# A change to a kernel

A Trainium2 kernel in raw Bass for eight cores. Each change is traced through the code before it is run; then its result is given, and at the end why.

## The inputs

From the reference program:

~~~python
kernel_name = 'mk_adaln_d1_jaxref_1024_270b5f'
~~~

The reference program's inputs, by name, type and shape, before any split over the cores:

~~~text
L0_attn_hidden_states: float32 [8, 2048, 1024]
L0_attn_Wq: float32 [1024, 1024]
L0_attn_Wk: float32 [1024, 1024]
L0_attn_Wv: float32 [1024, 1024]
L0_attn_conv_q: float32 [1024, 4]
L0_attn_conv_k: float32 [1024, 4]
L0_attn_conv_v: float32 [1024, 4]
L0_attn_Wb: float32 [1024, 4]
L0_attn_fir_short: float32 [4, 256, 3]
L0_attn_fir_long: float32 [4, 256, 31]
L0_attn_Wg: float32 [1024, 4]
L0_attn_bg: float32 [4]
L0_attn_Wl: float32 [1024, 12]
L0_attn_bl: float32 [12]
L0_attn_log_temp: float32 [4]
L0_attn_rms_w: float32 [256]
L0_attn_Wo: float32 [1024, 1024]
L0_ffn_weight: float32 [1024, 1024]
L0_ffn_aux_weight1: float32 [1024, 1024]
L0_ffn_aux_weight2: float32 [1024, 1024]
L0_ffn_bias: float32 [1024]
L0_c: float32 [8, 1024]
L0_wmod: float32 [1024, 6144]
~~~

## The kernel

This version passes the check below. Parts that the changes do not touch are left out, as marked.

~~~python
import numpy as np
import ml_dtypes
from collections import namedtuple
from contextlib import ExitStack
import concourse.bass as bass
import concourse.mybir as mybir
from concourse.bass_utils import run_bass_kernel_spmd
F32 = mybir.dt.float32
BF16 = mybir.dt.bfloat16
AF = mybir.ActivationFunctionType
ALU = mybir.AluOpType
AXL = mybir.AxisListType
BF = ml_dtypes.bfloat16
L = 2048
D = 1024
H = 4
NC = 16
NBLK = 8
NOF = 4
KINDS = ("k", "q", "v")
CB = dict(eye=0, md=128, ui=256, fa=384, fb=512, f64=640, ia=768, ic=896, one=1024, ones3=1028,
          ml=1156, mb=1284, ist=1412)
CB_W = 1444
CF = dict(mhalf=0, ebase=8, one=14)
CF_W = 16
# ... lines 26 to 93 left out
def _prep_core_inputs(ins, bidx, consts):
# ... lines 95 to 117 left out
    m["small"] = np.concatenate(
        [np.tile(b20, (128, 2)), np.tile(g("L0_attn_log_temp"), (128, 1)),
         col8(np.tile(g("L0_attn_rms_w"), 4))], axis=1)
# ... lines 121 to 124 left out
Need = namedtuple("Need", "key")
Step = namedtuple("Step", "opts after ring nbanks first sem land")
class Queue:
    def __init__(self, name, sem):
        self.name = name
        self.sem = sem
        self.count = 0
        self.at = 0.0
        self.passed = {}
class Slots:
    def __init__(self, bufs):
        self.free = [(0.0, i, b, None) for i, b in enumerate(bufs)]
        self.n = len(bufs)
    def give(self, buf, tok):
        self.n += 1
        self.free.append((tok.at, self.n, buf, tok))
        self.free.sort(key=lambda s: s[:2])
    def ready(self, n):
        return self.free[n - 1][0] if len(self.free) >= n else None
    def take(self, n):
        got, self.free = self.free[:n], self.free[n:]
        return got
class Share:
    def __init__(self, pool, cap):
        self.pool = pool
        self.cap = cap
    def give(self, buf, tok):
        self.cap += 1
        self.pool.give(buf, tok)
    def ready(self, n):
        return self.pool.ready(n) if n <= self.cap else None
    def take(self, n):
        self.cap -= n
        return self.pool.take(n)
class Program:
    HOP = 120.0
    PIPE = 160.0
    SLACK = 150.0
    def __init__(self, queues, target, e):
        self.q = queues
        self.target = target
        self.e = e
        self.board = {}
        self.dma_at = 0.0
        self.values = {}
    def post(self, *key_tok):
        assert key_tok[:-1] not in self.board, key_tok[:-1]
        self.board[key_tok[:-1]] = key_tok[-1]
    def start_of(self, step, name):
        q = self.q[name]
        t = q.at
        for tok in step.after:
            t = max(t, tok.at + self.HOP)
        if step.ring is not None:
            t = max(t, step.ring.ready(step.nbanks) + self.HOP)
        return t
# ... lines 181 to 183 left out
        after = list(step.after)
        banks = None
# ... lines 186 to 264 left out
def mmw(n):
    return max(56.0, 4.0 + 0.43 * n)
def build_nc():
    nc = bass.Bass("TRN2", target_bir_lowering=False)
    din = {}
    def dram(name, shape, dt=F32, kind="ExternalInput"):
        din[name] = nc.dram_tensor(name, shape, dt, kind=kind).ap()
        return din[name]
# ... lines 273 to 293 left out
    with stack:
        def sb(name, cols, dt=BF16, parts=128, on=stack):
            return on.enter_context(nc.sbuf_tensor(name, [parts, cols], dt))
        def sem(name):
            return stack.enter_context(nc.semaphore(name))
        eng_sem = {n: sem("s_" + n) for n in ("tensor", "vector", "scalar", "gpsimd", "sync")}
        def st(eng, after, emits, work, first=0.0, ring=None, nbanks=1):
            return Step({eng: (emits, work)}, [t for t in after if t is not None], ring, nbanks, first, None, 0.0)
        def either(after, vec, vwork, act, awork, first=0.0):
            return Step({"vector": (vec, vwork), "scalar": (act, awork)},
                        [t for t in after if t is not None], None, 1, first, None, 0.0)
        def dma(eng, sm, after, emits, nbytes, first=0.0):
            return Step({eng: (emits, 60.0 if eng == "sync" else 600.0)}, [t for t in after if t is not None],
                        None, 1, first, sm, nbytes / 330.0)
        def evac(after, out, src, n, first=0.0):
            return either(after, [lambda e: e.tensor_copy(out, src)], 160 + 1.04 * n,
                          [lambda e: e.copy(out, src)], 155 + 0.84 * n, first)
# ... lines 311 to 320 left out
        modc = sb("modc", 32, F32)
# ... lines 322 to 331 left out
        kst = [sb("kst%d" % i, 2048) for i in range(2)]
        C = lambda name, n=128: cb[:, CB[name]:CB[name] + n]
        eye = C("eye")
        one11 = cf[0:1, CF["one"]:CF["one"] + 1]
        pro = ExitStack()
        with pro:
            P_ = lambda name, cols, dt=BF16, parts=128: sb(name, cols, dt, parts, pro)
# ... lines 339 to 357 left out
        E = sb("E", 1024)
        NN = sb("NN", 1024)
        Tst = [sb("Tst%d" % i, 512) for i in range(2)]
        gt = [sb("gt%d" % i, 192, F32) for i in range(2)]
        S = sb("S", 2048)
        ktm = sb("ktm", 1024)
        att = sb("att", 512)
        Xb = sb("X", 1024)
# ... lines 366 to 372 left out
        with pa:
            A = lambda name, cols, dt=BF16, parts=128: sb(name, cols, dt, parts, pa)
            wv_sb = A("wv_sb", 8192)
            cdiag = A("cdiag", 96 * 128)
            xs = [A("xs%d" % i, 1024, F32) for i in range(2)]
            xn = [A("xn%d" % i, 1024) for i in range(2)]
            lnst = [A("lnst%d" % i, 34, F32) for i in range(2)]
            hb = [A("h%d" % i, 2048) for i in range(2)]
            zb = {k: A("z_" + k, 8 * 260) for k in KINDS}
        pc_ = ExitStack()
        with pc_:
            B = lambda name, cols, dt=BF16, parts=128: sb(name, cols, dt, parts, pc_)
            gb_rep = B("gb_rep", 1024, F32)
            xf = [B("xf%d" % i, 1024, F32) for i in range(4)]
            ofm = [B("ofm%d" % i, 1024) for i in range(NOF)]
            xn2 = [B("xn2_%d" % i, 1024) for i in range(2)]
            h2 = [B("h2_%d" % i, 1024) for i in range(2)]
            th = [B("th%d" % i, 1024, F32) for i in range(2)]
            bst = [B("bst%d" % i, 40, F32) for i in range(2)]
            brow3 = B("brow3", 1024, BF16, 3)
        dn = [stack.enter_context(nc.psum_tensor("ps%d" % i, [128, 512], F32)) for i in range(8)]
        block = stack.enter_context(nc.Block())
        s_c = sem("s_consts")
        s_fl = sem("s_fir")
        s_pool = {n: sem("s_" + n) for n in ("wbgl", "w2a", "w2b", "w1a", "w1b", "w3a", "w3b", "sa", "ca",
                                             "wk0", "wk1", "wq0", "wq1", "wv0", "wv1", "wo")}
        s_x = [sem("s_x%d" % i) for i in range(2)]
        s_o = sem("s_o")
        s_rd = sem("s_rd")
        s_bf = sem("s_bf")
        s_rep = sem("s_rep")
        s_w = sem("s_w123")
        s_mst = sem("s_mst")
        s_of = [sem("s_of%d" % i) for i in range(NOF)]
        s_xf = [sem("s_xf%d" % i) for i in range(4)]
        s_out = [sem("s_out%d" % i) for i in range(4)]
        s_row = [sem("s_row%d" % i) for i in range(2)]
        s_wl = sem("s_wl")
        def bview(bank):
            return bank.bitcast(BF16)
        def weave(target, handle):
            queues = {n: Queue(n, s) for n, s in eng_sem.items()}
            prog = Program(queues, target, handle)
            post = prog.post
            banks = Slots([d[:, :] for d in dn])
            ring = Share(banks, 8)
            ring_v = Share(banks, 2)
            ring_x = Share(banks, 2)
            ring_l = Share(banks, 1)
            ring_i = Share(banks, 3)
            ring_p = Share(banks, 2)
# ... lines 424 to 430 left out
            def loads():
                tok = yield dma("sync", s_c, [], [
                    lambda e: e.dma_start(cb[:], din["cb"][:, :]),
                    lambda e: e.dma_start(cf[:], din["cf"][:, :]),
                    lambda e: e.dma_start(small[:], din["small"][:, :]),
                    lambda e: e.dma_start(convw[:], din["convw"][:, :]),
                    lambda e: e.dma_start(ccol[:], din["ccol"][:, :]),
                ], 5e5, 1e6)
                post("consts", tok)
                flight = [None, None]
                def load(n, out, src, nb, after=()):
                    t = yield dma("gpsimd", s_pool[n], list(after) + [flight[0]],
                                  [lambda e: e.dma_start(out, src)], nb, 1e5)
                    flight[:] = [flight[1], t]
                    return t
# ... lines 446 to 515 left out
            def row_of(v, half, src, tok, after_row):
                c = yield Need(("cfm",))
                mm = yield st("tensor", [tok, c], lambda b: [
                    (lambda e, g=g: e.matmul(b[0:1, :], cfm[:, g:g + 1], src(g), start=(g == 0), stop=(g == 7)))
                    for g in range(8)], 8 * mmw(512), ring=ring)
                post("row_mm", v, half, mm)
                row = rowb[:, 0:512]
                ev = yield evac([mm] + after_row, row, mm.banks[0][0:1, :], 512)
                ring.give(mm.banks[0], ev)
                return row, ev
            def col_of(v, half, row, ev, plus):
                mm = yield st("tensor", [ev], lambda b: [
                    (lambda e, i=i: e.matmul(b[:, i:i + 1], row[0:1, 128 * i:128 * (i + 1)], one11, start=True, stop=True))
                    for i in range(4)], 500, ring=ring)
                o = 8 * v + 4 * half
                e2 = yield st("vector", [mm], [lambda e, b=mm.banks[0]: e.tensor_scalar(
                    modc[:, o:o + 4], b[:, 0:4], plus, None, ALU.add)], 160)
                ring.give(mm.banks[0], e2)
                return mm, e2
            def mod_front():
                free = []
                for v, name in ((0, "sa"), (1, "ca")):
                    tok = yield Need((name,))
                    src = (wq_sb, wv_sb)[v]
                    for half in range(2):
                        row, ev = yield from row_of(v, half, lambda g: src[:, 1024 * g + 512 * half:1024 * g + 512 * half + 512],
                                                    tok, free)
                        mm, e2 = yield from col_of(v, half, row, ev, float(v))
                        free = [mm]
                        post("mod", v, half, e2)
                post("rowfree", mm)
# ... lines 547 to 591 left out
            def w123():
                last = []
                ws = {("w2", 0): ("w2a",), ("w2", 1): ("w2b",), ("w1", 0): ("w1a",), ("w1", 1): ("w1b",)}
                for half, e0 in ((0, 0), (1, 0), (0, 4), (1, 4)):
                    a = yield Need(ws[("w2", e0 // 4)])
                    b_ = yield Need(ws[("w1", half)])
                    for eb_ in range(e0, e0 + 4):
                        mm = yield st("tensor", [a, b_], lambda b, eb_=eb_, half=half: [
                            (lambda e, g=g: e.matmul(
                                b[:, :], w2_sb[:, 1024 * g + 128 * eb_:1024 * g + 128 * (eb_ + 1)],
                                w1t_sb[:, 1024 * g + 512 * half:1024 * g + 512 * half + 512],
                                start=(g == 0), stop=(g == 7))) for g in range(8)], 8 * mmw(512), -600, ring=ring)
                        ev = yield evac([mm], w12t[:, 1024 * eb_ + 512 * half:1024 * eb_ + 512 * half + 512], mm.banks[0], 512)
                        ring.give(mm.banks[0], ev)
                        last.append(ev)
                outs = []
                for half in range(2):
                    t3 = yield Need(("w3a",) if half == 0 else ("w3b",))
                    for cblk in range(8):
                        mm = yield st("tensor", [t3] + last, lambda b, cblk=cblk, half=half: [
                            (lambda e, g=g: e.matmul(
                                b[:, :], w12t[:, 1024 * g + 128 * cblk:1024 * g + 128 * (cblk + 1)],
                                w3_sb[:, 1024 * g + 512 * half:1024 * g + 512 * half + 512],
                                start=(g == 0), stop=(g == 7))) for g in range(8)], 8 * mmw(512), -600, ring=ring)
                        ev = yield evac([mm], w2_sb[:, 1024 * cblk + 512 * half:1024 * cblk + 512 * half + 512], mm.banks[0], 512)
                        ring.give(mm.banks[0], ev)
                        outs.append(ev)
                t = yield dma("sync", s_w, outs, [lambda e: e.dma_start(w123_d[:, :], w2_sb[:])], 2e6)
                post("w123_mm", mm)
                post("w123_done", t)
            def ln():
                for b in range(NBLK):
                    app = []
                    for i in range(2):
                        n = 2 * b + i
                        fr = prog.board.get(("x_used", n - 2))
                        ld = yield dma("sync", s_x[i], [fr], [lambda e, n=n, i=i: e.dma_start(xs[i][:], x_r[n, :, :])], 5e5)
                        app.append(ld)
                    s = lnst[b % 2]
                    toks = []
                    for i in range(2):
                        t = yield st("vector", [app[i]] + ([prog.board[("ln_app", b - 2)]] if b >= 2 else []), [
                            (lambda e, i=i, hf=hf: e.bn_stats(s[:, 12 * i + 6 * hf:12 * i + 6 * hf + 6],
                                                              xs[i][:, 512 * hf:512 * (hf + 1)])) for hf in range(2)], 1350)
                        toks.append(t)
                    t = yield st("vector", toks, [
                        (lambda e, i=i: e.bn_aggr(s[:, 24 + 2 * i:26 + 2 * i], s[:, 12 * i:12 * i + 12])) for i in range(2)], 340)
                    t = yield st("vector", [t], [lambda e: e.tensor_scalar(
                        s[:, 28:30], s[:, 25:29:2], 1e-5, None, ALU.add)], 160)
                    t = yield st("gpsimd", [t], [lambda e: e.tensor_tensor(
                        s[:, 30:32], s[:, 28:30], cf[:, 0:2], ALU.pow)], 600)
                    tn = yield st("vector", [t], [lambda e: e.scalar_tensor_tensor(
                        s[:, 32:34], s[:, 24:28:2], -1.0, s[:, 30:32], ALU.mult, ALU.mult)], 160)
                    trd = [prog.board.get(("xn_used", b - 1))]
                    if b >= 1:
                        trd = [(yield Need(("xn_used", b - 1)))]
                    ap = []
                    for i in range(2):
                        u = yield either([t, tn] + trd, [lambda e, i=i: e.tensor_scalar(
                            xn[i][:], xs[i][:], s[:, 24 + 2 * i:25 + 2 * i], s[:, 30 + i:31 + i], ALU.subtract, ALU.mult)], 830,
                            [lambda e, i=i: e.activation(xn[i][:], xs[i][:], AF.Identity, bias=s[:, 32 + i:33 + i],
                                                         scale=s[:, 30 + i:31 + i])], 1240)
                        post("x_used", 2 * b + i, u)
                        ap.append(u)
                    post("ln_app", b, ap[1])
                    mods = []
                    for v in range(2):
                        for half in range(2):
                            mods.append((yield Need(("mod", v, half))))
                    hfree = []
                    if b >= 2:
                        for k in KINDS:
                            hfree.append((yield Need(("proj_mm", k, b - 2))))
                        hfree.append((yield Need(("bgl_mm", b - 2))))
                    hv = hb[b % 2]
                    evs = []
                    for q4 in range(2):
                        mm = yield st("tensor", ap, lambda bk, q4=q4: [
                            (lambda e, g=g, i=i: e.transpose(
                                bview(bk)[:, 256 * (g % 4) + 128 * i:256 * (g % 4) + 128 * (i + 1)],
                                xn[i][:, 128 * g:128 * (g + 1)], eye))
                            for g in range(4 * q4, 4 * q4 + 4) for i in range(2)], 8 * mmw(128), 500, ring=ring)
                        bk = mm.banks[0]
                        sl = [(g, hv[:, 256 * g:256 * (g + 1)], bview(bk)[:, 256 * (g % 4):256 * (g % 4 + 1)],
                               modc[:, 8 + g:9 + g], modc[:, g:g + 1]) for g in range(4 * q4, 4 * q4 + 4)]
                        ev = yield either(
                            [mm] + mods + hfree,
                            [(lambda e, o=o, s_=s_, a=a, c=c: e.tensor_scalar(o, s_, a, c, ALU.mult, ALU.add))
                             for _, o, s_, a, c in sl], 4 * 405,
                            [(lambda e, o=o, s_=s_, a=a, c=c: e.activation(o, s_, AF.Identity, bias=c, scale=a))
                             for _, o, s_, a, c in sl], 4 * 550, 300)
                        ring.give(bk, ev)
                        evs.append(ev)
                    post("xn_used", b, mm)
                    post("h", b, evs)
            wsb = {"k": wk_sb, "q": wq_sb, "v": wv_sb}
            def proj():
                for b in range(NBLK):
                    hv = hb[b % 2]
                    h_ok = yield Need(("h", b))
                    for k in KINDS:
                        wt = wsb[k]
                        zv = zb[k][:].rearrange("p (m t) -> p m t", m=8)
                        for p in range(4):
                            w_ok = yield Need(("w" + k, p // 2))
                            zfree = []
                            if b > 0:
                                zfree = [(yield Need(("conv_mm", k, b - 1))), (yield Need(("z_head", k, b)))]
                            bk = None
                            for i in range(2):
                                for g4 in (0, 4):
                                    part = lambda bk: [
                                        (lambda e, g=g: e.matmul(
                                            bk[:, 256 * i:256 * (i + 1)],
                                            wt[:, 2048 * p + 256 * g + 128 * i:2048 * p + 256 * g + 128 * (i + 1)],
                                            hv[:, 256 * g:256 * (g + 1)], start=(g == 0), stop=(g == 7)))
                                        for g in range(g4, g4 + 4)]
                                    if bk is None:
                                        mm = yield st("tensor", h_ok + [w_ok], part, 4 * mmw(256), -300, ring=ring_p)
                                        bk = mm.banks[0]
                                    else:
                                        mm = yield st("tensor", h_ok + [w_ok], part(bk), 4 * mmw(256), -300)
                            ev = yield evac([mm] + zfree, zv[:, 2 * p:2 * p + 2, 4:260],
                                            bk.rearrange("p (m t) -> p m t", m=2), 512, 200)
                            ring_p.give(bk, ev)
                            post("z", k, b, p, ev)
                        post("proj_mm", k, b, mm)
            def conv():
                for b in range(NBLK):
                    for ki, k in enumerate(KINDS):
                        zv = zb[k][:].rearrange("p (m t) -> p m t", m=8)
# ... lines 723 to 878 left out
                def spread(j, src, after):
                    t = yield st("vector", after, [lambda e: e.tensor_tensor(
                        E[:, 512 * j:512 * (j + 1)].rearrange("p (h b t) -> p h b t", h=4, b=4),
                        src.unsqueeze(2).broadcast_to([128, 4, 4, 32]), mb, ALU.mult)], 425, 800)
                    return t
# ... lines 884 to 1038 left out
            def spectra():
                flt = yield Need(("filters",))
                for n in range(NC):
# ... lines 1042 to 1044 left out
                    for nm, mat, fw, dst, src in (("a", "fa", 0, y1, vt), ("b", "fb", 1, y2, vt), ("c", "f64", 2, yc, eb)):
                        fwt = (fwa, fwb, fwc)[fw]
                        sofs = vts if nm != "c" else [(yield Need(("e_ok", n)))]
                        for half in range(2):
                            fwk = yield Need(("fw", fw, half))
                            mm = yield st("tensor", sofs, lambda bk, half=half, src=src, mat=mat: [lambda e: e.matmul(
                                bk[:, :], C(mat), src[:, 512 * half:512 * (half + 1)], start=True, stop=True)],
                                mmw(512), ring=ring_x)
                            post("xf_mm", n, nm, half, (mm, [fwk] + yfree, dst, fwt))
# ... lines 1054 to 1056 left out
            def products():
                for n in range(NC):
                    ys = {}
                    for nm in "abc":
                        for half in range(2):
                            mm, after, dst, fwt = yield Need(("xf_mm", n, nm, half))
                            bk = mm.banks[0]
                            t = yield st("vector", [mm] + after, [lambda e: e.tensor_tensor(
                                dst[:, 512 * half:512 * (half + 1)], bk, fwt[:, 512 * half:512 * (half + 1)], ALU.mult)], 690)
                            ring_x.give(bk, t)
                            ys[nm, half] = t
                    post("ys", n, ys)
            def longs():
                for n in range(NC):
# ... lines 1071 to 1074 left out
                    for half in range(2):
# ... lines 1076 to 1082 left out
                        t = yield st("vector", [mm] + sm, [
                            (lambda e, h=h, bk=bk: e.scalar_tensor_tensor(
                                mos[n % 2][:, 256 * h:256 * (h + 1)], bk[:, 256 * (h % 2):256 * (h % 2 + 1)],
                                ex[:, c, h, 2:3], m01[h][:], ALU.mult, ALU.add)) for h in (2 * half, 2 * half + 1)], 960)
                        ring_l.give(bk, t)
                        post("mfin", n, 2 * half, t)
                        post("mfin", n, 2 * half + 1, t)
                        mfs.append(t)
                    post("l_mm", n, mm)
                    post("vmix", n, mfs[-1])
                    post("m", n, mfs)
            def bfront():
                for n in range(NC):
                    b, c = divmod(n, 2)
                    kv = lambda m: kst[b % 2][:, 1024 * c + 128 * m:1024 * c + 128 * (m + 1)]
                    qv = lambda m: qst[b % 2][:, 1024 * c + 128 * m:1024 * c + 128 * (m + 1)]
                    fk = yield Need(("fm", "k", b))
                    mm = yield st("tensor", [fk], lambda tb: [
                        (lambda e, m=m: e.transpose(bview(tb)[:, 128 * m:128 * (m + 1)], kv(m), eye))
                        for m in range(8)], 8 * mmw(128), -100, ring=ring)
                    post("kt_mm", n, mm)
                    tb = mm.banks[0]
                    fr = [(yield Need(("su_mm", n - 1)))] if n >= 1 else [(yield Need(("w123_done",)))]
                    t = yield either([mm] + fr, [lambda e: e.tensor_copy(ktm[:], bview(tb))], 691,
                                     [lambda e: e.copy(ktm[:], bview(tb))], 1000)
                    ring.give(tb, t)
                    post("ktm", n, t)
                    fq = yield Need(("fm", "q", b))
                    mm = yield st("tensor", [fk, fq], lambda bk: [
                        (lambda e, h=h, d=d: e.matmul(bk[:, 128 * h:128 * (h + 1)], kv(2 * h + d), qv(2 * h + d),
                                                      start=(d == 0), stop=(d == 1)))
                        for h in range(4) for d in range(2)], 8 * mmw(128), -100, ring=ring)
                    post("att_mm", n, mm)
                    bk = mm.banks[0]
                    fr = [(yield Need(("o_mm", n - 1)))] if n >= 1 else []
                    t = yield st("vector", [mm] + fr, [lambda e: e.tensor_tensor(
                        att[:].rearrange("p (h t) -> p h t", h=4), bk.rearrange("p (h t) -> p h t", h=4),
                        C("ui").unsqueeze(1).broadcast_to([128, 4, 128]), ALU.mult)], 690)
                    ring.give(bk, t)
                    post("att", n, t)
            def recur():
                s_ok = []
                su = None
                for n in range(NC):
                    b, c = divmod(n, 2)
                    kv = lambda m: kst[b % 2][:, 1024 * c + 128 * m:1024 * c + 128 * (m + 1)]
                    qv = lambda m: qst[b % 2][:, 1024 * c + 128 * m:1024 * c + 128 * (m + 1)]
                    fk = yield Need(("fm", "k", b))
                    vb = yield Need(("vb_ok", n))
                    T_ok = yield Need(("T", n))
                    xts = []
                    if n > 0:
                        for p in range(2):
                            mm = yield st("tensor", [fk] + s_ok, lambda bk, p=p: [
                                (lambda e, h=h, d=d: e.matmul(
                                    bk[:, 256 * (h % 2):256 * (h % 2 + 1)], kv(2 * h + d),
                                    S[:, 512 * h + 256 * d:512 * h + 256 * (d + 1)], start=(d == 0), stop=(d == 1)))
                                for h in (2 * p, 2 * p + 1) for d in range(2)], 4 * mmw(256), 1500, ring=ring_r)
                            bk = mm.banks[0]
                            t = yield st("vector", [mm, vb, ymm], [
                                (lambda e, h=h, bk=bk: e.scalar_tensor_tensor(
                                    Xb[:, 256 * h:256 * (h + 1)], bk[:, 256 * (h % 2):256 * (h % 2 + 1)],
                                    nbt[:, 4 * n + h:4 * n + h + 1], vbs[n % 2][:, 256 * h:256 * (h + 1)],
                                    ALU.mult, ALU.add)) for h in (2 * p, 2 * p + 1)], 960, 1500)
                            ring_r.give(bk, t)
                            xts.append(t)
                        post("ks_mm", n, mm)
                        post("x_tok", n, xts[1])
                        X = Xb
                        fq = yield Need(("fm", "q", b))
                        qs = yield st("tensor", [fq] + s_ok, lambda b0, b1: [
                            (lambda e, h=h, d=d, bk=(b0, b1)[h // 2]: e.matmul(
                                bk[:, 256 * (h % 2):256 * (h % 2 + 1)], qv(2 * h + d),
                                S[:, 512 * h + 256 * d:512 * h + 256 * (d + 1)], start=(h % 2 == 0 and d == 0),
                                stop=False, skip_group_check=True))
                            for h in range(4) for d in range(2)], 8 * mmw(256), 1000, ring=ring_q, nbanks=2)
                        post("qs_mm", n, qs)
                    else:
                        xts = [vb, vb]
                        X = vbs[0]
# ... lines 1163 to 1228 left out
            def norm_of_outputs():
                obn = ob[:].bitcast(BF16)
                last = []
                for n in range(NC):
# ... lines 1233 to 1237 left out
                    t = yield st("vector", [t], [lambda e: e.tensor_scalar(
                        ost[:, 4:8], ost[:, 0:4], 256e-5, None, ALU.add)], 160, 300)
                    t = yield st("gpsimd", [t], [lambda e: e.tensor_tensor(ost[:, 8:12], ost[:, 4:8], cf[:, 0:4], ALU.pow)],
                                 1015, 600)
                    t = yield st("scalar", [t], [lambda e: e.mul(obn[:, 0:256], ob[:, 0:256], ost[:, 8:9])], 506, 100)
                    for hs in ((1,), (2, 3)):
                        t = yield either([t], [(lambda e, h=h: e.tensor_scalar(
                            obn[:, 256 * h:256 * (h + 1)], ob[:, 256 * h:256 * (h + 1)], ost[:, 8 + h:9 + h], None, ALU.mult))
                            for h in hs], 500 * len(hs),
                            [(lambda e, h=h: e.mul(obn[:, 256 * h:256 * (h + 1)], ob[:, 256 * h:256 * (h + 1)],
                                                   ost[:, 8 + h:9 + h])) for h in hs], 506 * len(hs), 100)
                    last = [t]
                    t = yield dma("sync", s_o, [t], [lambda e: e.dma_start(o_d[n, :, :], obn[:, 0:1024])], 2.5e5)
                    post("o_sp", n, t)
            def next_weights():
                rest = []
                for v in (2, 4, 3, 5):
                    for i in range(4):
                        rest.append((yield Need(("mrest", v, i))))
                rp = yield dma("sync", s_rep, rest, [
                    lambda e: e.dma_start(ga_rep, row_d[0:1, :].broadcast_to([128, 1024]))], 5e5)
                post("ga", rp)
                kd = yield Need(("proj_mm", "k", NBLK - 1))
                wo_ok = yield dma("gpsimd", s_pool["wo"], [kd], [lambda e: e.dma_start(wk_sb[:], din["wo"][:, :])], 4e6)
                for g in range(8):
                    t = yield st("vector", [wo_ok, rp], [lambda e: e.scalar_tensor_tensor(
                        wk_sb[:, 1024 * g:1024 * (g + 1)], wk_sb[:, 1024 * g:1024 * (g + 1)], rmsw16[:, g:g + 1],
                        ga_rep, ALU.mult, ALU.mult)], 1220)
                post("wo_f", t)
            def next_product():
                qd = yield Need(("proj_mm", "q", NBLK - 1))
                wd = yield Need(("w123_done",))
                w_ok = yield dma("sync", s_wl, [qd, wd], [lambda e: e.dma_start(wq_sb[:], w123_d[:, :])], 2e6)
                rest = []
                for v in (2, 4, 3, 5):
                    for i in range(4):
                        rest.append((yield Need(("mrest", v, i))))
                xu = [(yield Need(("x_used", 2 * NBLK - 2))), (yield Need(("x_used", 2 * NBLK - 1)))]
                late = []
                for key in [("conv_mm", "k", NBLK - 1), ("xn_used", NBLK - 1), ("proj_mm", "v", NBLK - 2), ("bgl_mm", NBLK - 2)]:
                    late.append((yield Need(key)))
                biasf = zb["k"][0:1, 0:2048].bitcast(F32)
                brow, brow2 = xs[0][0:1, :], xs[1][0:1, :]
                bh = [hb[0][0:1, 0:1024], hb[0][0:1, 1024:2048], xn[0][0:1, :]]
                bl = yield dma("sync", s_bf, late, [lambda e: e.dma_start(biasf, din["biasf"][:, :])], 4e3)
                toks = []
                for half in range(2):
                    mm = yield st("tensor", [w_ok] + rest, lambda bk, half=half: [
                        (lambda e, g=g: e.matmul(bk[0:1, :], sbc[:, g:g + 1],
                                                 wq_sb[:, 1024 * g + 512 * half:1024 * g + 512 * half + 512],
                                                 start=(g == 0), stop=(g == 7))) for g in range(8)],
                        8 * mmw(512), ring=ring)
                    t = yield st("vector", [mm, bl] + xu + late, [lambda e, half=half, b=mm.banks[0]: e.tensor_tensor(
                        brow[:, 512 * half:512 * (half + 1)], biasf[:, 512 * half:512 * (half + 1)], b[0:1, :], ALU.add)], 690)
                    ring.give(mm.banks[0], t)
                    toks.append(t)
                sbmm = mm
                src = brow
                for i in range(3):
                    t = yield st("scalar", toks, [lambda e, i=i, src=src: e.copy(bh[i], src)], 1000)
                    if i < 2:
                        dst = (brow2, brow)[i]
                        t = yield st("vector", [t], [lambda e, i=i, src=src, dst=dst: e.tensor_tensor(
                            dst, src, bh[i], ALU.subtract)], 1200)
                        src = dst
                    toks = [t]
                for g in range(8):
                    t = yield st("vector", [sbmm, w_ok] + rest, [lambda e: e.tensor_scalar(
                        wq_sb[:, 1024 * g:1024 * (g + 1)], wq_sb[:, 1024 * g:1024 * (g + 1)],
                        modc[:, 24 + g:25 + g], None, ALU.mult)], 430)
                post("w123_f", t)
                over = []
                for key in [("proj_mm", "v", NBLK - 1), ("bgl_mm", NBLK - 1), ("xn_used", NBLK - 1)] + [
                        ("conv_mm", k, NBLK - 1) for k in KINDS]:
                    over.append((yield Need(key)))
                t = yield dma("sync", s_rd, toks + over, [
                    (lambda e, i=i: e.dma_start(brow3[i:i + 1, :], bh[i])) for i in range(3)], 6e3)
                over.append(t)
                post("over", over)
                rp = yield dma("sync", s_rep, over + [(yield Need(("ga",)))], [
                    lambda e: e.dma_start(gb_rep[:], row_d[1:2, :].broadcast_to([128, 1024]))], 5e5)
                post("rep", rp)
            def cloads():
                over = yield Need(("over",))
                for n in range(NC):
                    i, j = n % NOF, n % 4
                    sp = yield Need(("o_sp", n))
                    after = over if n < NOF else [(yield Need(("wo_mm", n - NOF)))]
                    t = yield dma("sync", s_of[i], after + [sp], [lambda e: e.dma_start(
                        ofm[i][:].rearrange("p (m t) -> p m t", m=8), o_d[n, :, :], transpose=True)], 5e5)
                    post("ofm", n, t)
                    after = over if n < 4 else [(yield Need(("out", n - 4)))]
                    t = yield dma("sync", s_xf[j], after, [lambda e: e.dma_start(xf[j][:], x_r[n, :, :])], 5e5)
                    post("xf", n, t)
            def output():
# ... lines 1333 to 1344 left out
            def ln2a():
                for n in range(NC):
                    x = xf[n % 4]
                    bs = bst[n % 2]
                    fr = [(yield Need(("xn2", n - 2)))] if n >= 2 else []
                    xts, sts = [], []
                    for half in range(2):
                        mm, xt = yield Need(("wo_half", n, half))
                        t2 = yield st("vector", [mm, xt], [lambda e, half=half, b=mm.banks[0]: e.tensor_tensor(
                            x[:, 512 * half:512 * (half + 1)], x[:, 512 * half:512 * (half + 1)], b, ALU.add)], 690)
                        ring.give(mm.banks[0], t2)
                        xts.append(t2)
                        t = yield st("vector", [t2] + fr, [lambda e, half=half: e.bn_stats(
                            bs[:, 12 + 6 * half:18 + 6 * half], x[:, 512 * half:512 * (half + 1)])], 680)
                        sts.append(t)
                    post("x2", n, xts)
                    t = yield st("vector", sts, [lambda e: e.bn_aggr(bs[:, 24:26], bs[:, 12:24])], 170)
                    t = yield st("vector", [t], [lambda e: e.tensor_scalar(bs[:, 26:27], bs[:, 25:26], 1e-5, None, ALU.add)], 160)
                    post("lnvar", n, t)
            def ln2b():
                over = yield Need(("over",))
                for n in range(NC):
                    x = xf[n % 4]
                    bs = bst[n % 2]
                    t = yield Need(("lnvar", n))
                    t = yield st("gpsimd", [t], [lambda e: e.tensor_tensor(bs[:, 27:28], bs[:, 26:27], cf[:, 0:1], ALU.pow)], 500, 2000)
                    fr = [(yield Need(("h2t", n - 2)))] if n >= 2 else over
                    tn = yield st("vector", [t], [lambda e: e.scalar_tensor_tensor(
                        bs[:, 28:29], bs[:, 24:25], -1.0, bs[:, 27:28], ALU.mult, ALU.mult)], 160)
                    t = yield either([t, tn] + fr, [lambda e: e.tensor_scalar(
                        xn2[n % 2][:], x[:], bs[:, 24:25], bs[:, 27:28], ALU.subtract, ALU.mult)], 830,
                        [lambda e: e.activation(xn2[n % 2][:], x[:], AF.Identity, bias=bs[:, 28:29],
                                                scale=bs[:, 27:28])], 1240)
                    post("xn2", n, t)
                    mm = yield st("tensor", [t], lambda tb: [
                        (lambda e, m=m: e.transpose(bview(tb)[:, 128 * m:128 * (m + 1)],
                                                    xn2[n % 2][:, 128 * m:128 * (m + 1)], eye))
                        for m in range(8)], 8 * mmw(128), 300, ring=ring)
                    post("h2t", n, mm)
                    tb = mm.banks[0]
                    fr = [(yield Need(("f_mm", n - 2)))] if n >= 2 else over
                    t = yield either([mm] + fr, [lambda e: e.tensor_copy(h2[n % 2][:], bview(tb))], 691,
                                     [lambda e: e.copy(h2[n % 2][:], bview(tb))], 1000)
                    ring.give(tb, t)
                    post("h2", n, t)
            def ffn():
                wf = [(yield Need(("w123_f",)))] + (yield Need(("over",)))
                for n in range(NC):
                    t = yield Need(("h2", n))
                    for half in range(2):
                        mm = yield st("tensor", [t] + wf, lambda bk, half=half: [
                            (lambda e, g=g: e.matmul(
                                bk[:, :], h2[n % 2][:, 128 * g:128 * (g + 1)],
                                wq_sb[:, 1024 * g + 512 * half:1024 * g + 512 * half + 512], start=(g == 0), stop=False))
                            for g in range(8)] + [lambda e: e.matmul(
                                bk[:, :], cb[0:3, CB["ones3"]:CB["ones3"] + 128], brow3[:, 512 * half:512 * (half + 1)],
                                start=False, stop=True)], 9 * mmw(512), ring=ring)
                        post("f_half", n, half, mm)
                    post("f_mm", n, mm)
            def final():
                rp = yield Need(("rep",))
                over = yield Need(("over",))
                for n in range(NC):
                    x = xf[n % 4]
                    xts = yield Need(("x2", n))
                    ths = []
                    thf = [(yield Need(("fin", n - 2)))] if n >= 2 else over
                    for half in range(2):
                        mm = yield Need(("f_half", n, half))
# ... lines 1414 to 1418 left out
            def residual():
                rp = yield Need(("rep",))
                for n in range(NC):
                    x = xf[n % 4]
                    xts = yield Need(("x2", n))
                    ths = yield Need(("th", n))
                    t3 = yield st("vector", ths + [rp], [lambda e: e.tensor_tensor(
                        th[n % 2][:], th[n % 2][:], gb_rep[:], ALU.mult)], 1150)
                    t4 = yield st("vector", [t3] + xts, [lambda e: e.tensor_tensor(x[:], x[:], th[n % 2][:], ALU.add)], 1150)
                    post("fin", n, t4)
                    t = yield dma("sync", s_out[n % 4], [t4], [lambda e, n=n: e.dma_start(out_r[n, :, :], x[:])], 5e5)
                    post("out", n, t)
            prog.run([loads(), setup(), filters(), mod_front(), w123(), ln(), recur(), outs_of_recurrence(), norm_of_outputs(), inverse(),
                      gates(), bfront(), vtokens(), mixing(), vscaled(),
                      spectra(), products(), longs(), conv(), proj(), mod_rest(), next_weights(), next_product(), cloads(),
                      output(), ln2a(), ln2b(), ffn(), final(), residual()])
            outs = [prog.board[("out", n)] for n in range(NC - 4, NC)]
            if target == "sync":
                for t in outs:
                    handle.wait_ge(t.sem, t.value)
        @block.tensor
        def _(e):
            weave("tensor", e)
        @block.vector
        def _(e):
            weave("vector", e)
        @block.scalar
        def _(e):
            weave("scalar", e)
        @block.gpsimd
        def _(e):
            weave("gpsimd", e)
        @block.sync
        def _(e):
            weave("sync", e)
    return nc
def kernel(**inputs):
    consts = _build_consts()
    nc = build_nc()
    in_maps = [_prep_core_inputs(inputs, b, consts) for b in range(8)]
    res = run_bass_kernel_spmd(nc, in_maps, core_ids=list(range(8)))
    return np.stack([r["out"] for r in res.results], axis=0).reshape(8, L, D)
~~~

## The check

Each version is built for the chip and then run in the instruction-level simulator with its race detector on. The run must end, and the outputs must be finite and agree with the reference within bounds. A version can fail by a data race, a semaphore race, a deadlock, NaN or inf, wrong values, a read of memory that it has not written, or a refusal by the build. The simulator fills memory that was never written with NaN and refuses most reads of bytes that still belong to an earlier tile.

## Change 1, to the kernel above

~~~diff
--- before.py
+++ after.py
@@ -382,14 +382,14 @@
         pc_ = ExitStack()
         with pc_:
             B = lambda name, cols, dt=BF16, parts=128: sb(name, cols, dt, parts, pc_)
+            brow3 = B("brow3", 1024, BF16, 3)
             gb_rep = B("gb_rep", 1024, F32)
             xf = [B("xf%d" % i, 1024, F32) for i in range(4)]
             ofm = [B("ofm%d" % i, 1024) for i in range(NOF)]
-            xn2 = [B("xn2_%d" % i, 1024) for i in range(2)]
-            h2 = [B("h2_%d" % i, 1024) for i in range(2)]
+            xn2 = [B("xn2_%d" % i, 1024) for i in range(3)]
+            h2 = [B("h2_%d" % i, 1024) for i in range(3)]
             th = [B("th%d" % i, 1024, F32) for i in range(2)]
             bst = [B("bst%d" % i, 40, F32) for i in range(2)]
-            brow3 = B("brow3", 1024, BF16, 3)
         dn = [stack.enter_context(nc.psum_tensor("ps%d" % i, [128, 512], F32)) for i in range(8)]
         block = stack.enter_context(nc.Block())
         s_c = sem("s_consts")
@@ -408,6 +408,9 @@
         s_out = [sem("s_out%d" % i) for i in range(4)]
         s_row = [sem("s_row%d" % i) for i in range(2)]
         s_wl = sem("s_wl")
+        s_kt = sem("s_kt")
+        s_h = [sem("s_h%d" % i) for i in range(4)]
+        s_h2 = [sem("s_h2%d" % i) for i in range(3)]
         def bview(bank):
             return bank.bitcast(BF16)
         def weave(target, handle):
@@ -642,9 +645,9 @@
                         s[:, 30:32], s[:, 28:30], cf[:, 0:2], ALU.pow)], 600)
                     tn = yield st("vector", [t], [lambda e: e.scalar_tensor_tensor(
                         s[:, 32:34], s[:, 24:28:2], -1.0, s[:, 30:32], ALU.mult, ALU.mult)], 160)
-                    trd = [prog.board.get(("xn_used", b - 1))]
+                    trd = []
                     if b >= 1:
-                        trd = [(yield Need(("xn_used", b - 1)))]
+                        trd = yield Need(("xn_used", b - 1))
                     ap = []
                     for i in range(2):
                         u = yield either([t, tn] + trd, [lambda e, i=i: e.tensor_scalar(
@@ -664,25 +667,20 @@
                             hfree.append((yield Need(("proj_mm", k, b - 2))))
                         hfree.append((yield Need(("bgl_mm", b - 2))))
                     hv = hb[b % 2]
+                    turned = []
+                    for i in range(2):
+                        u = yield dma("sync", s_h[2 * (b % 2) + i], [ap[i]] + hfree, [lambda e, i=i: e.dma_start(
+                            hv.rearrange("p (g t) -> p g t", g=8)[:, :, 128 * i:128 * (i + 1)], xn[i][:], transpose=True)], 2.5e5)
+                        turned.append(u)
+                    post("xn_used", b, turned)
                     evs = []
                     for q4 in range(2):
-                        mm = yield st("tensor", ap, lambda bk, q4=q4: [
-                            (lambda e, g=g, i=i: e.transpose(
-                                bview(bk)[:, 256 * (g % 4) + 128 * i:256 * (g % 4) + 128 * (i + 1)],
-                                xn[i][:, 128 * g:128 * (g + 1)], eye))
-                            for g in range(4 * q4, 4 * q4 + 4) for i in range(2)], 8 * mmw(128), 500, ring=ring)
-                        bk = mm.banks[0]
-                        sl = [(g, hv[:, 256 * g:256 * (g + 1)], bview(bk)[:, 256 * (g % 4):256 * (g % 4 + 1)],
-                               modc[:, 8 + g:9 + g], modc[:, g:g + 1]) for g in range(4 * q4, 4 * q4 + 4)]
-                        ev = yield either(
-                            [mm] + mods + hfree,
-                            [(lambda e, o=o, s_=s_, a=a, c=c: e.tensor_scalar(o, s_, a, c, ALU.mult, ALU.add))
-                             for _, o, s_, a, c in sl], 4 * 405,
-                            [(lambda e, o=o, s_=s_, a=a, c=c: e.activation(o, s_, AF.Identity, bias=c, scale=a))
-                             for _, o, s_, a, c in sl], 4 * 550, 300)
-                        ring.give(bk, ev)
+                        sl = [(g, hv[:, 256 * g:256 * (g + 1)], modc[:, 8 + g:9 + g], modc[:, g:g + 1])
+                              for g in range(4 * q4, 4 * q4 + 4)]
+                        ev = yield st("vector", turned + mods, [
+                            (lambda e, o=o, a=a, c=c: e.tensor_scalar(o, o, a, c, ALU.mult, ALU.add))
+                            for _, o, a, c in sl], 4 * 200, 300)
                         evs.append(ev)
-                    post("xn_used", b, mm)
                     post("h", b, evs)
             wsb = {"k": wk_sb, "q": wq_sb, "v": wv_sb}
             def proj():
@@ -1097,15 +1095,11 @@
                     kv = lambda m: kst[b % 2][:, 1024 * c + 128 * m:1024 * c + 128 * (m + 1)]
                     qv = lambda m: qst[b % 2][:, 1024 * c + 128 * m:1024 * c + 128 * (m + 1)]
                     fk = yield Need(("fm", "k", b))
-                    mm = yield st("tensor", [fk], lambda tb: [
-                        (lambda e, m=m: e.transpose(bview(tb)[:, 128 * m:128 * (m + 1)], kv(m), eye))
-                        for m in range(8)], 8 * mmw(128), -100, ring=ring)
-                    post("kt_mm", n, mm)
-                    tb = mm.banks[0]
                     fr = [(yield Need(("su_mm", n - 1)))] if n >= 1 else [(yield Need(("w123_done",)))]
-                    t = yield either([mm] + fr, [lambda e: e.tensor_copy(ktm[:], bview(tb))], 691,
-                                     [lambda e: e.copy(ktm[:], bview(tb))], 1000)
-                    ring.give(tb, t)
+                    t = yield dma("sync", s_kt, [fk] + fr, [lambda e: e.dma_start(
+                        ktm[:].rearrange("p (m t) -> p m t", m=8), kst[b % 2][:, 1024 * c:1024 * (c + 1)],
+                        transpose=True)], 2.5e5)
+                    post("kt_mm", n, t)
                     post("ktm", n, t)
                     fq = yield Need(("fm", "q", b))
                     mm = yield st("tensor", [fk, fq], lambda bk: [
@@ -1274,8 +1268,9 @@
                         rest.append((yield Need(("mrest", v, i))))
                 xu = [(yield Need(("x_used", 2 * NBLK - 2))), (yield Need(("x_used", 2 * NBLK - 1)))]
                 late = []
-                for key in [("conv_mm", "k", NBLK - 1), ("xn_used", NBLK - 1), ("proj_mm", "v", NBLK - 2), ("bgl_mm", NBLK - 2)]:
+                for key in [("conv_mm", "k", NBLK - 1), ("proj_mm", "v", NBLK - 2), ("bgl_mm", NBLK - 2)]:
                     late.append((yield Need(key)))
+                late += yield Need(("xn_used", NBLK - 1))
                 biasf = zb["k"][0:1, 0:2048].bitcast(F32)
                 brow, brow2 = xs[0][0:1, :], xs[1][0:1, :]
                 bh = [hb[0][0:1, 0:1024], hb[0][0:1, 1024:2048], xn[0][0:1, :]]
@@ -1307,9 +1302,10 @@
                         modc[:, 24 + g:25 + g], None, ALU.mult)], 430)
                 post("w123_f", t)
                 over = []
-                for key in [("proj_mm", "v", NBLK - 1), ("bgl_mm", NBLK - 1), ("xn_used", NBLK - 1)] + [
+                for key in [("proj_mm", "v", NBLK - 1), ("bgl_mm", NBLK - 1)] + [
                         ("conv_mm", k, NBLK - 1) for k in KINDS]:
                     over.append((yield Need(key)))
+                over += yield Need(("xn_used", NBLK - 1))
                 t = yield dma("sync", s_rd, toks + over, [
                     (lambda e, i=i: e.dma_start(brow3[i:i + 1, :], bh[i])) for i in range(3)], 6e3)
                 over.append(t)
@@ -1368,24 +1364,18 @@
                     bs = bst[n % 2]
                     t = yield Need(("lnvar", n))
                     t = yield st("gpsimd", [t], [lambda e: e.tensor_tensor(bs[:, 27:28], bs[:, 26:27], cf[:, 0:1], ALU.pow)], 500, 2000)
-                    fr = [(yield Need(("h2t", n - 2)))] if n >= 2 else over
+                    fr = [(yield Need(("h2t", n - 3)))] if n >= 3 else over
                     tn = yield st("vector", [t], [lambda e: e.scalar_tensor_tensor(
                         bs[:, 28:29], bs[:, 24:25], -1.0, bs[:, 27:28], ALU.mult, ALU.mult)], 160)
                     t = yield either([t, tn] + fr, [lambda e: e.tensor_scalar(
-                        xn2[n % 2][:], x[:], bs[:, 24:25], bs[:, 27:28], ALU.subtract, ALU.mult)], 830,
-                        [lambda e: e.activation(xn2[n % 2][:], x[:], AF.Identity, bias=bs[:, 28:29],
+                        xn2[n % 3][:], x[:], bs[:, 24:25], bs[:, 27:28], ALU.subtract, ALU.mult)], 830,
+                        [lambda e: e.activation(xn2[n % 3][:], x[:], AF.Identity, bias=bs[:, 28:29],
                                                 scale=bs[:, 27:28])], 1240)
                     post("xn2", n, t)
-                    mm = yield st("tensor", [t], lambda tb: [
-                        (lambda e, m=m: e.transpose(bview(tb)[:, 128 * m:128 * (m + 1)],
-                                                    xn2[n % 2][:, 128 * m:128 * (m + 1)], eye))
-                        for m in range(8)], 8 * mmw(128), 300, ring=ring)
-                    post("h2t", n, mm)
-                    tb = mm.banks[0]
-                    fr = [(yield Need(("f_mm", n - 2)))] if n >= 2 else over
-                    t = yield either([mm] + fr, [lambda e: e.tensor_copy(h2[n % 2][:], bview(tb))], 691,
-                                     [lambda e: e.copy(h2[n % 2][:], bview(tb))], 1000)
-                    ring.give(tb, t)
+                    fr = [(yield Need(("f_mm", n - 3)))] if n >= 3 else over
+                    t = yield dma("sync", s_h2[n % 3], [t] + fr, [lambda e: e.dma_start(
+                        h2[n % 3][:].rearrange("p (m t) -> p m t", m=8), xn2[n % 3][:], transpose=True)], 2.5e5)
+                    post("h2t", n, t)
                     post("h2", n, t)
             def ffn():
                 wf = [(yield Need(("w123_f",)))] + (yield Need(("over",)))
@@ -1394,7 +1384,7 @@
                     for half in range(2):
                         mm = yield st("tensor", [t] + wf, lambda bk, half=half: [
                             (lambda e, g=g: e.matmul(
-                                bk[:, :], h2[n % 2][:, 128 * g:128 * (g + 1)],
+                                bk[:, :], h2[n % 3][:, 128 * g:128 * (g + 1)],
                                 wq_sb[:, 1024 * g + 512 * half:1024 * g + 512 * half + 512], start=(g == 0), stop=False))
                             for g in range(8)] + [lambda e: e.matmul(
                                 bk[:, :], cb[0:3, CB["ones3"]:CB["ones3"] + 128], brow3[:, 512 * half:512 * (half + 1)],
~~~

### Trace

1. Diff in order.
 - `pc_` allocations: `brow3` moves to the front; `xn2` and `h2` go from 2 to 3 buffers.
 - New semaphores: `s_kt`, four `s_h`, three `s_h2`.
 - `ln`: `trd` takes the list posted under `xn_used`. Sixteen PE transposes become two DMA transposes into `hb[b % 2]`, then in-place vector `tensor_scalar`.
 - `bfront`: `ktm` is filled by a DMA transpose of `kst`; `kt_mm` and `ktm` carry its token.
 - `next_product`: `late` and `over` add the `xn_used` list.
 - `ln2b`: `xn2`, `h2` indexed mod 3, DMA transpose, waits at n-3. `ffn` reads `h2[n % 3]`.

2. Space of `pc_`, per partition. brow3 0..2048, gb_rep 2048..6144, xf 6144..22528, ofm 22528..30720, xn2 30720..36864, h2 36864..43008, th 43008..51200, bst 51200..51520. The `pa` side, sizes added up without padding: wv_sb 0..16384, cdiag ..40960, xs ..49152, xn ..53248, lnst ..53520, hb ..61712, zb ..74192. `pc_` stays inside the extent that `pa` already takes, so the total does not grow.

3. Do the moved buffers clobber live `pa` bytes? brow3 now lies on wv_sb. Its DMA waits `toks + over`, with `proj_mm v 7` in `over`. gb_rep waits `over`. xf and ofm wait `over` for the first trips. xn2 and h2 use `over` for n < 3, which covers the third buffer at n=2. h2[2] is 40960..43008, on xs[0], which is `brow`; th[1] is 47104..51200, reaching xn[0], which is `bh[2]`. The last reader of those is the `s_rd` DMA. Its token is appended by `over.append(t)` before `post("over", over)`, and `thf` is `over` for n < 2. All closed.

4. bst is now on xn[1], and `ln2a` has `fr = []` for n=0 and 1. Does `bn_stats` into bst wait for the last transpose of xn[1]? It waits t2, which works on `x = xf[n % 4]` after `xt`. The printed xf load waits `over`, and `over += yield Need(("xn_used", NBLK - 1))` holds both transposes. The lines of `output` that pass `xt` are left out, but t2 reads the loaded xf data, so its wait is that load's token. The order holds along that chain.

5. Layout in `ln`. Old: columns 256g+128i.. of h hold the transpose of `xn[i][:, 128g:128(g+1)]`, after the evacuation. New: the destination is `[:, :, 128i:128(i+1)]` of a (g t) view with t=256, shape [128, 8, 128]. Element (p, g, t) receives xn[i][t, 128g+p]. For g=3, i=1 that is columns 896..1023, and the old PSUM column 256*3+128 lands in the same place. The convention equals that of the existing `ofm` load, 128 x 1024 to `p m t`. The modulation then uses the same `modc` columns. The bytes agree.

6. Legality of the transposes. xn, kst, xn2, hb, ktm, h2 are BF16 by the default of `sb`. Partitions are 128, the destination is SBUF, and starts are multiples of 256 bytes. The Trainium skill's DMA page asks for an HWDGE issuer, an SBUF destination, 2-byte data, partitions in multiples of 16 and 32-byte alignment. Each is met by `sync`. The source is SBUF instead of DRAM; the same page names an SBUF-to-SBUF DmaTranspose. The destination's later dimensions step within a partition. What the builder demands beyond that for a stepped destination is not shown.

7. Two transposes in flight: `ln` i=0 and i=1, `ktm`, `h2` and `ofm` may overlap. All are issued from `sync`, one descriptor stream; the skill's corruption case is between different streams. No printed transpose is issued elsewhere. The hazard does not arise.

8. Order in `ln`. Trip b=0: the DMA waits `[ap[i]]`, then vector waits `turned + mods`. Trip b=1: `trd` is both tokens of b=0, so xn[i] is not overwritten under the DMA. Trip b=2: the DMA into hb[0] waits `proj_mm` for k, q, v and `bgl_mm` of b=0, which are all listed readers. Trip b=7 is the same with b=5. The modulation no longer lists `hfree`, but it waits on DMAs that waited for it. In place, output and input access patterns are identical, and no partial overlap exists. Both `ev` tokens are posted in `h`.

9. `s_h[2*(b%2)+i]`: b=0 reaches 16, b=2 reaches 32, b=6 reaches 64. Can the b=2 increment come before a b=0 wait is done? DMA b=2 waits `proj_mm(.,0)`, which waited `h(0)`, which waited both `turned(0)`. The other waiters are ap(1); DMA b=2 needs ap(2)[i], which waits xn_used(1), whose DMAs each wait their ap(1). Both ap(1) steps are thereby past their waits. No mixed increments.

10. `ktm`. Old block m of ktm was `kv(m)` transposed; new (p, m, t) is kst[t, 1024c+128m+p], the same. DMA n waits `fk` and `su_mm(n-1)`; n=0 waits `w123_done`, the same reuse guard as the old evacuation. `s_kt` goes 16, 32, ... 256, and n+1 is behind `su_mm(n)`, the consumer of ktm n, so one DMA is in flight. The `su` lines are in the omitted part of `recur`.

11. Does the rewrite of kst still wait for the DMA read? Before, `kt_mm` was a PE token; now `post("kt_mm", n, t)` gives the DMA's. The rewrite is in the omitted part of `conv`; the key still denotes the read of kst. Nothing printed shows an unguarded rewrite.

12. `ln2b`. n=0,1,2 use buffers 0,1,2 under `over`. n=3 waits `h2t(0)` for xn2[0] and `f_mm(0)` for h2[0]. n=15 uses buffer 0 with `h2t(12)` and `f_mm(12)`. `s_h2[0]`: the increment of n=3 is behind `f_mm(0)`, which waited `h2(0)`, and behind xn2(3), which waited `h2t(0)`. `ffn` indexes mod 3 as well. bst stays mod 2, still guarded by `xn2(n-2)`. x is only read here.

13. Late reuse in `next_product`. hb[0] as `bh` waits `proj_mm v 6` and `bgl_mm 6`; xn[0] as `bh[2]` waits both `xn_used(7)` through `late`. `late` and `over` stay flat lists of tokens because `+=` is used. `trd` is a list too, as `[t, tn] + trd` requires.

14. Deadlock? `sync` is in order, but every Need names a key posted by earlier trips: xn_used(b-1), su_mm(n-1), f_mm(n-3). Removing the PE steps only frees ring banks. Names `s_h0..3`, `s_h20..22` and `s_kt` are distinct. No cycle is seen.

15. Weighing: no printed line gives a fault. The riskiest new access is the stepped DMA transpose from xn into hb; it is closed by `[ap[i]] + hfree` before it, and by `turned + mods` and `xn_used` after it. What remains is the builder's acceptance of SBUF-source transposes and the omitted `conv` and `su` waits. A pass is forecast.

Verdict before the run: it passes the check (chance of passing: 77 in 100).

### Result

The version passed the check. It also gave the right result on a Trainium2 chip.

## Why change 1 passed

A near version failed with a data race:

~~~text
RaceCondition: Single-core race (core 0)
READ(xn0) without proper synchronization with prior op WRITE(brow3) that updates s_rd to 16, but this READ only waited on s_rd >= 0. Both are SDMA packets (numbered per (queue, engine) ring, over the whole run, in the order their producers registered them): prior is packets on HWDGE queue of SP (qSPDynamicHW) engines 0,1,2,3,4,5,6,7,8,9,10,11,12,13,14,15 (#84 on engine 0); current is packets on HWDGE queue of SP (qSPDynamicHW) engines 0,1,2,3,4,5,6,7,8,9,10,11,12,13,14,15 (#86 on engine 0): the two DMAs spray these bytes over their engines differently (or the simulator does not know which engi [cut]
[cut]
~~~

From that version to this one:

~~~diff
--- before.py
+++ after.py
@@ -383,4 +383,5 @@
         with pc_:
             B = lambda name, cols, dt=BF16, parts=128: sb(name, cols, dt, parts, pc_)
+            brow3 = B("brow3", 1024, BF16, 3)
             gb_rep = B("gb_rep", 1024, F32)
             xf = [B("xf%d" % i, 1024, F32) for i in range(4)]
@@ -390,5 +391,4 @@
             th = [B("th%d" % i, 1024, F32) for i in range(2)]
             bst = [B("bst%d" % i, 40, F32) for i in range(2)]
-            brow3 = B("brow3", 1024, BF16, 3)
         dn = [stack.enter_context(nc.psum_tensor("ps%d" % i, [128, 512], F32)) for i in range(8)]
         block = stack.enter_context(nc.Block())
~~~

The weak point is the `s_rd` step, which issues `e.dma_start(brow3[i:i + 1, :], bh[i])` for i = 0..2 with no wait between the three. It is safe only if `brow3` shares no bytes with any `bh[i]`. `bh[2]` is `xn[0][0:1, :]`. Per partition, counted from the common start of `pa` and `pc_`, `xn[0]` is 49152..51200.

The near version declared `brow3` after `bst`. With three `xn2` and three `h2` buffers, 4096 bytes more in all than in the passing kernel, that puts it at 49472..51520, on 1728 bytes of `xn[0]`. The write of `brow3[0:1, :]` on partition 0 then meets the third DMA's read of `bh[2]`. The message names WRITE(brow3), READ(xn0), packets #84 and #86, and a read that waited on `s_rd` >= 0. First and third DMA is the likely pair.

Here `brow3 = B("brow3", 1024, BF16, 3)` stands first, at 0..2048 on `wv_sb`. No source lies there, and `over` waits for `("proj_mm", "v", NBLK - 1)`. In the kernel before the change `brow3` stood at 45376..47424, on `xs[1]`, clear of the sources.

The rule comes from the message and the DMA page of the Trainium skill: one queue does not order a DMA's read after an earlier DMA's write.

The trace in hindsight. The forecast was right. Steps 2 and 3 decided it by placing `brow3` on `wv_sb` behind `over`, but no step compared it with the sources of its own three DMAs.
Step 3, "The last reader of those is the `s_rd` DMA": for `brow` it is the last scalar copy, which `toks` covers.
Step 6, "starts are multiples of 256 bytes": by step 2, `hb` starts at 53520, which is 209 × 256 + 16, and no multiple of 32 either; base and padding are not printed.
Step 14, "every Need names a key posted by earlier trips": `("mod", v, half)` and `("h2", n)` are not.
Steps 4, 10 and 11 rested partly on left-out lines. The result settles the acceptance of SBUF-source transposes and the unseen `conv` and `su` waits.

To carry over. When added buffers shift a region that reuses another region's bytes, recompute every later buffer's span. Compare the destination of a group of DMAs issued without waits with the sources of that same group, not only with earlier readers.
